# A change to a kernel

A Trainium2 kernel in Tile for eight cores. Each change is traced through the code before it is run; then its result is given, and at the end why.

## The inputs

From the reference program:

~~~python
kernel_name = 'mk_hybrid_d1_jaxref_r4_5baa11'
~~~

The reference program's inputs, by name, type and shape, before any split over the cores:

~~~text
L0_attn_a_x: bfloat16 [1, 4096, 256]
L0_attn_a_Wi: bfloat16 [256, 256]
L0_attn_a_bi: bfloat16 [256]
L0_attn_a_Wf: bfloat16 [256, 256]
L0_attn_a_bf: bfloat16 [256]
L0_attn_a_Wo: bfloat16 [256, 256]
L0_attn_a_bo: bfloat16 [256]
L0_attn_a_Ws: bfloat16 [256, 256]
L0_attn_a_bs: bfloat16 [256]
L0_attn_a_gamma: bfloat16 [256]
L0_attn_a_beta: bfloat16 [256]
L0_attn_b_Wq: bfloat16 [256, 256]
L0_attn_b_bq: bfloat16 [256]
L0_attn_b_Wk: bfloat16 [256, 256]
L0_attn_b_bk: bfloat16 [256]
L0_attn_b_Wv: bfloat16 [256, 256]
L0_attn_b_bv: bfloat16 [256]
L0_attn_b_Wo: bfloat16 [256, 256]
L0_attn_b_bo: bfloat16 [256]
L0_ffn_W_r: bfloat16 [256, 256]
L0_ffn_W_k: bfloat16 [256, 256]
L0_ffn_W_v: bfloat16 [256, 256]
L0_ffn_mu_r: bfloat16 [256]
L0_ffn_mu_k: bfloat16 [256]
~~~

## The kernel

This version passes the check below. Parts that the changes do not touch are left out, as marked.

~~~python
import numpy as np
import ml_dtypes
from contextlib import ExitStack
import concourse.bass as bass
from concourse import mybir
BF = mybir.dt.bfloat16
F32 = mybir.dt.float32
I32 = mybir.dt.int32
ACT = mybir.ActivationFunctionType
OP = mybir.AluOpType
AX = mybir.AxisListType
ENG = mybir.EngineType
GROUP = [list(range(8))]
S = 4096
D = 256
TL = 514
EPS = 1e-5
NEG = -30000.0
HALF = ((0, 257), (257, 514))
NB = 8
LAG = 3
GUARD = 4
SAFE = 65536.0
LOG_SET = "natural_log_exp_and_others"
SIG_SET = "sigmoid_and_others"
def input_shard_spec():
    return {"L0_attn_a_x": (None, ("core_a", "core_b", "hbm"), None)}
def window(ap, start, dims):
    return bass.AP(ap.tensor, ap.offset + start, [list(ap.ap[0])] + [list(d) for d in dims])
def const_tables():
    ident = np.eye(128, dtype=np.float32)
    k = np.arange(128)
    neg = np.where(k[:, None] < k[None, :], NEG, 0.0).astype(np.float32)
    sel = np.zeros((128, 32), np.float32)
    for s in range(8):
        sel[16 * s : 16 * s + 16, s] = 1.0
    on, off = ident - 1.0 / D, np.full((128, 128), -1.0 / D)
    table = np.concatenate([ident, on, off, on, np.full((128, 128), 1.0 / D), neg, sel], axis=1)
    core = np.zeros((8, 128, 9), np.float32)
    for r in range(8):
        if r:
            core[r, :, 0] = 1.0
            core[r, :, r] = 1.0
    rows = np.zeros((8, S), np.float32)
    rows[4:] = 1.0
    return table.astype(ml_dtypes.bfloat16), core, rows.astype(ml_dtypes.bfloat16)
def bank_stream():
    banks = []
    half = None
    for j in range(NB):
        o = 4 * j
        if j % 2:
# ... lines 53 to 56 left out
        if j % 2 == 0:
            banks.append([(j, o + 2, 256, 256, 0, True)])
            half = len(banks) - 1
    return banks
def kernel(tc, ins, outs):
    nc = tc.nc
# ... lines 63 to 68 left out
    pid = nc.sync.partition_id()
    pid_g = nc.gpsimd.partition_id()
    with ExitStack() as es:
        P = es.enter_context(tc.sbuf_pool(name="persist", bufs=1))
        xr = x[0, :, :]
        xt = P.tile([128, 4, 256], BF, name="xt")
        xh = P.tile([2, 256], BF, name="xh")
        ends = P.tile([2, 8, 256], BF, name="ends")
        for n in (2, 0):
            nc.sync.dma_start(out=xt[:, n : n + 2, :], in_=xr[128 * n : 128 * n + 256, :].rearrange("(n p) f -> p n f", p=128))
        cst = P.tile([128, 800], BF, name="cst")
# ... lines 80 to 85 left out
        def load_w(name, eng):
            t = P.tile([128, 2, 256], BF, name=name)
            eng.dma_start(out=t[:], in_=ins[name][:, :].rearrange("(t p) c -> p t c", p=128))
            return t
        def load_v(dst, i, name, perm):
            src = ins[name][:]
            if perm:
                src = src.rearrange("(s h a) -> h s a", h=2, a=16)
                dst = dst[2 * i : 2 * i + 2, :].rearrange("h (s a) -> h s a", a=16)
            else:
                src = src.rearrange("(h p) -> h p", p=128)
                dst = dst[2 * i : 2 * i + 2, :]
            nc.sync.dma_start(out=dst, in_=src)
        epst = P.tile([128, 1], F32, name="epst")
        nc.gpsimd.memset(epst[:], EPS)
        zero = P.tile([128, TL], F32, name="zero")
        nc.gpsimd.memset(zero[:], 0.0)
        zeros = P.tile([128, 32], BF, name="zeros")
        nc.gpsimd.memset(zeros[:], 0.0)
        wf = load_w("L0_attn_a_Wf", nc.scalar)
        nc.scalar.dma_start(out=cst[:], in_=table[:, :])
        wi = load_w("L0_attn_a_Wi", nc.scalar)
        ws = load_w("L0_attn_a_Ws", nc.gpsimd)
        vec_a = P.tile([8, 128], BF, name="vec_a")
        vec_b = P.tile([16, 128], BF, name="vec_b")
# ... lines 111 to 113 left out
        percore = P.tile([128, 9], F32, name="percore")
# ... lines 115 to 128 left out
        sg = P.tile([128, 8, 4], F32, name="sg")
        mg = P.tile([1, 8, 2], F32, name="mg")
        QT = P.tile([128, S], BF, name="QT")
        KT = P.tile([128, S], BF, name="KT")
        VT = P.tile([32, S], BF, name="VT")
        x2p = P.tile([128, 2, 8, 65], BF, name="x2p")
        RAW = P.tile([128, 1 + S], BF, name="raw")
        ATT = [P.tile([128, 8, 65], BF, name=f"att{g}") for g in range(NB)]
        fin_t = [P.tile([128, 8, 256], BF, name=f"fin{g}") for g in range(NB // 2)]
        FIN = [fin_t[j // 2][64 * (j % 2) : 64 * (j % 2) + 64, :, :] for j in range(NB)]
        VN = P.tile([128, 32, 2, 32], BF, name="VN")
        cc = es.enter_context(
            tc.collective(
                replica_groups=GROUP,
                shared_outs=[ends[:], sg[:], mg[:], QT[:], KT[:], VT[:], x2p[:]] + [t[:] for t in ATT] + [t[:] for t in fin_t],
                sems=10 + 2 * NB,
            )
        )
        sem_c, sem_m, sem_v, sem_x = cc.sems[:4]
        sem_qk = cc.sems[4:8]
        sem_e, sem_tail = cc.sems[8 + 2 * NB :]
        sem_a = cc.sems[8 : 8 + NB]
        sem_f = cc.sems[8 + NB : 8 + 2 * NB]
        inc = cc.remote_dma_broadcast_einops(ends[:], xt[126:128, 3, :], remote_sem=sem_e, repeat="R p f -> S p R f")
        cc.wait_inc(sem_e, inc, acquire=[ends[:]])
        idle = P.tile([128, 512], BF, name="idle")
# ... lines 155 to 159 left out
        W = es.enter_context(tc.sbuf_pool(name="weights", bufs=1))
        B = es.enter_context(tc.sbuf_pool(name="att", bufs=1))
        A = es.enter_context(tc.sbuf_pool(name="pre", bufs=1))
        with tc.psum_pool(name="prep", bufs=1) as PS, tc.manual_schedule(engines={ENG.PE, ENG.Activation, ENG.DVE}):
            used = {"mm": 0, "sm": 0}
            def slot(kind, n, k):
                k = used[kind] % n if k is None else k
                used[kind] = k + 1
                return f"{kind}{k}"
            def mm_tile(k=None):
                return PS.tile([128, 2, 512], F32, name="mm", tag=slot("mm", 3, k), bufs=1)
            def sm_tile(dt=F32, shape=(128, 512), k=None):
                return PS.tile(list(shape), dt, name="sm", tag=slot("sm", 2, k), bufs=1)
            def tt(out_, a, b, op, eng=None):
                (eng or nc.vector).tensor_tensor(out=out_, in0=a, in1=b, op=op)
            def keep_warm(n, t=None):
                t = sm_tile(k=0)[:] if t is None else t
                for _ in range(n):
                    nc.tensor.matmul(t, lhsT=idle[:, 0:128], rhs=idle[:], start=True, stop=True)
            keep_warm(11)
            st = A.tile([128, 5, 6], F32, name="st")
            mv = A.tile([128, 5, 2], F32, name="mv")
            xn_t = A.tile([128, 4, 256], BF, name="xn_t")
            xn_h = A.tile([2, 256], BF, name="xn_h")
            blocks = [(xt[:, n, :], xn_t[:, n, :], 128, n) for n in range(4)] + [(xh[:], xn_h[:], 2, 4)]
            lv = A.tile([128, 5], F32, name="lv")
            rs1 = A.tile([128, 5], F32, name="rs1")
            nc.scalar.preload_act_table_set(LOG_SET)
            def statistics(lo, hi, r):
                for src, _, _, n in sorted(blocks[lo:hi], key=lambda b: b[3] < 2):
                    nc.vector.bn_stats(out=st[:r, n, :], in_=src)
                for n in range(lo, hi):
                    nc.vector.bn_aggr(out=mv[:r, n, :], in_=st[:r, n, :])
                nc.scalar.activation(lv[:r, lo:hi], mv[:r, lo:hi, 1], ACT.Ln, bias=epst[:r])
                nc.scalar.activation(rs1[:r, lo:hi], lv[:r, lo:hi], ACT.Exp, scale=-0.5)
            statistics(0, 4, 128)
            nc.gpsimd.tensor_copy(xh[:, None, :], ends[:, bass.ds((pid_g + 7) % 8, 1), :])
            statistics(4, 5, 2)
            nc.scalar.preload_act_table_set(SIG_SET)
# ... lines 199 to 201 left out
            def to_channels(h, srcs):
                t = sm_tile(BF, (128, TL))
                for src, r, n in srcs:
                    c0 = 0 if n == 4 else 2 + 128 * n
                    nc.tensor.transpose(t[:, c0 : c0 + r], src[:, 128 * h : 128 * h + 128], ident[:r, :r])
                return t
            def vec_columns(vec, n, name):
                t = sm_tile(BF, (128, n))
                nc.tensor.transpose(t[:], vec[:], ident[:n, :n])
                v = W.tile([128, n], F32, name=name)
                nc.vector.tensor_copy(v[:], t[:])
                return v
            xnT = [A.tile([128, TL], BF, name=f"xnT{h}") for h in range(2)]
            tx = [to_channels(h, [(b[1], b[2], b[3]) for b in blocks]) for h in range(2)]
            nc.vector.tensor_copy(xnT[0][:], tx[0][:])
            nc.vector.tensor_copy(xnT[1][:], tx[1][:])
            VA = vec_columns(vec_a, 8, "VA")
            bias_i, bias_f, bias_o, bias_s = [[VA[:, 2 * i + m : 2 * i + m + 1] for m in range(2)] for i in range(4)]
            VB = W.tile([128, 16], F32, name="VB")
            om_t = W.tile([128, 4], F32, name="om")
            def gate(w, m, dst, bias, func, closed=None):
                t = mm_tile()
                for c, (lo, hi) in enumerate(HALF):
                    for kt in range(2):
                        nc.tensor.matmul(t[:, c, 0:257], lhsT=w[:, kt, 128 * m : 128 * m + 128], rhs=xnT[kt][:, lo:hi],
                                         start=kt == 0, stop=kt == 1 and (c == 1 or closed is None), skip_group_check=True)
                    if c == 0 and closed is not None:
                        nc.tensor.matmul(t[:, 0, 0:2], lhsT=ident, rhs=closed, start=False, stop=True, skip_group_check=True)
                nc.scalar.activation(dst[:].rearrange("p (c f) -> p c f", c=2), t[:, :, 0:257], func, bias=bias)
            pay = A.tile([128, 67], F32, name="pay")
            no_halo = A.tile([128, 2], BF, name="no_halo")
            tc.keep_in_program_order(
                nc.gpsimd.tensor_scalar(out=no_halo[:], in0=not_first.to_broadcast([128, 2]), scalar1=1e9, scalar2=-1e9,
                                        op0=OP.mult, op1=OP.add))
            gf, go, cum, hl = [], [], [], []
            for m in range(2):
                f_ = A.tile([128, TL], F32, name=f"f{m}")
                i_ = A.tile([128, TL], BF, name=f"i{m}")
                s_ = A.tile([128, TL], BF, name=f"s{m}")
                b_ = A.tile([128, TL], BF, name=f"b{m}")
                ch = A.tile([128, 2, TL], BF, name=f"ch{m}")
# ... lines 243 to 245 left out
                def decay_scan():
                    nc.vector.tensor_tensor_scan(out=ch[:, 0, :], data0=f_[:], data1=zero[:], initial=1.0,
                                                 op0=OP.mult, op1=OP.add)
                if m == 0:
                    decay_scan()
                else:
# ... lines 252 to 254 left out
                    tree = A.tile([128, 256], F32, name="tree")
                    tt(tree[:], f_[:, 0:256], f_[:, 256:512], OP.mult, nc.gpsimd)
                    tt(tree[:, 0:128], tree[:, 0:128], tree[:, 128:256], OP.mult, nc.gpsimd)
                    tt(tree[:, 0:64], tree[:, 0:64], tree[:, 64:128], OP.mult, nc.gpsimd)
                tt(b_[:], i_[:], s_[:], OP.mult)
                if m == 1:
# ... lines 261 to 275 left out
            for m in range(2):
                o_ = A.tile([128, TL], BF, name=f"o{m}")
                gate(wo, m, o_, bias_o[m], ACT.Sigmoid)
                oh = A.tile([128, TL], BF, name=f"oh{m}")
                p_ = A.tile([128, TL], BF, name=f"pp{m}")
                tt(oh[:], o_[:], hl[m], OP.mult)
                tc.keep_in_program_order(nc.gpsimd.tensor_tensor(out=p_[:], in0=o_[:], in1=cum[m], op=OP.mult))
                og.append(oh)
                pp.append(p_)
# ... lines 285 to 290 left out
            def transposed(w, t=None):
                t = sm_tile(BF, (128, 2, 256)) if t is None else t
                for kt in range(2):
                    for ot in range(2):
                        nc.tensor.transpose(t[:, kt, 128 * ot : 128 * ot + 128], w[:, ot, 128 * kt : 128 * kt + 128], ident)
                return t
            def wv_prep(t):
                wv_ = W.tile([128, 2, 256], BF, name="wv_t")
                nc.vector.tensor_copy(wv_[:], t[:])
                return wv_
            def qkv_prep(t, nm):
                wt = W.tile([128, 2, 2, 128], BF, name="at_" + nm)
                for kt in range(2):
                    nc.vector.tensor_copy(wt[:, kt, :, :].rearrange("p h (s a) -> p h s a", a=16),
                                          t[:, kt, :].rearrange("p (s h a) -> p h s a", h=2, a=16))
                return wt
            xb = []
            for h in range(2):
                t = to_channels(h, [(xt[:, n, :], 128, n) for n in range(4)] + [(xh[:], 2, 4)])
                xb_ = A.tile([128, TL], BF, name=f"xb{h}")
# ... lines 311 to 318 left out
            def mixed(nm, t, scaled):
                cur = W.tile([128, 2, 256], BF, name="w_cur_" + nm)
                prv = W.tile([128, 2, 256], BF, name="w_prev_" + nm)
                for kt in range(2):
                    for dst, by in ((cur, mu), (prv, om)):
                        scaled(dst[:, kt, :], t[:, kt, :], by[nm][kt])
                fw[nm] = (cur, prv)
            mixed(*ffn_t[0], lambda o, i, c: nc.scalar.activation(o, i, ACT.Copy, scale=c))
            xc1 = [mm_tile(1 + c) for c in range(2)]
            for c, (lo, hi) in enumerate(HALF):
# ... lines 329 to 337 left out
            ao_h = W.tile([128, 2, 256], BF, name="ao_h")
            for ot in range(2):
                tc.keep_in_program_order(
                    nc.gpsimd.tensor_copy(ao_h[:, ot, :].rearrange("p (h s a) -> p h s a", h=2, a=16),
                                          a_o[:, ot, :].rearrange("p (s h a) -> p h s a", h=2, a=16)))
            pre = A.tile([128, 2, 8], F32, name="prefix")
# ... lines 344 to 347 left out
            hin = A.tile([128, 2], F32, name="hin")
            nc.vector.tensor_reduce(out=hin[:], in_=pre[:], axis=AX.X, op=OP.add)
            cenh = A.tile([128, 2, 256], BF, name="cenh")
# ... lines 351 to 361 left out
            def centre_add(t, src, lo, hi, first, end):
                for m in range(2):
                    for kt in range(2):
                        nc.tensor.matmul(t[:, m, 0 : hi - lo], lhsT=cen[0 if kt == m else 1], rhs=src[kt][:, lo:hi],
                                         start=first and kt == 0, stop=end and kt == 1, skip_group_check=True)
            def centred(parts, lo, hi, t):
                for i, src in enumerate(parts):
                    centre_add(t, src, lo, hi, i == 0, i == len(parts) - 1)
                return t
            def squares(t, n):
                sq = A.tile([128, 2, 257], BF, name="sq", tag="sq", bufs=2)
                nc.scalar.activation(sq[:, :, 0:n], t[:, :, 0:n], ACT.Square)
                return sq
            def inv_std(sq, n, var):
                for kt in range(2):
                    nc.tensor.matmul(var[:, 0:n], lhsT=avg, rhs=sq[:, kt, 0:n], start=kt == 0, stop=kt == 1)
                l_ = A.tile([128, 257], F32, name="lnv", tag="lnv", bufs=2)
                nc.scalar.activation(l_[:, 0:n], var[:, 0:n], ACT.Ln, bias=epst[:])
                rstd = A.tile([128, 257], F32, name="rstd", tag="rstd", bufs=2)
                nc.scalar.activation(rstd[:, 0:n], l_[:, 0:n], ACT.Exp, scale=-0.5)
                return rstd
            g_ = A.tile([128, 2, TL], BF, name="g")
            x1 = A.tile([128, 2, TL], BF, name="x1")
            xn1 = A.tile([128, 2, TL], BF, name="xn1")
# ... lines 386 to 393 left out
            for m in range(2):
                tt(x1[:, m, :], g_[:, m, :], xb[m][:], OP.add, nc.gpsimd)
            sq3 = [squares(xc3[c], 257) for c in range(2)]
            rs_3 = [inv_std(sq3[c], 257, sm_tile(k=c)) for c in range(2)]
# ... lines 398 to 406 left out
            FH = ((1, 257), (257, 514))
            ka = A.tile([128, 2, TL], BF, name="ka")
            rr = A.tile([128, 2, TL], BF, name="rr")
            uu = A.tile([128, 2, TL], BF, name="uu")
            x2 = A.tile([128, 2, TL], BF, name="x2")
            nc.gpsimd.memset(x2[:, :, 0:1], 0.0)
            x4a = sm_tile(k=0)[:].rearrange("p (m f) -> p m f", m=2)
            x4b = mm_tile(2)
            xc4 = [[t[:, m, 0:n] for m in range(2)] for t, n in ((x4a, 256), (x4b, 257))]
            def centre4(src, c, first):
                lo, hi = FH[c]
                for m in range(2):
                    for kt in range(2):
                        nc.tensor.matmul(xc4[c][m], lhsT=cen[0 if kt == m else 1], rhs=src[:, kt, lo:hi],
                                         start=first and kt == 0 and m <= c, stop=not first and kt == 1, skip_group_check=True)
            for c in (1, 0):
                centre4(x1, c, True)
            def shifted(nm, lo, hi):
                t = mm_tile(0 if nm == "k" else 1)
                for m in range(2):
                    for i, (w, d) in enumerate(((fw[nm][0], 0), (fw[nm][1], 1))):
                        for kt in range(2):
                            nc.tensor.matmul(t[:, m, 0 : hi - lo], lhsT=w[:, kt, 128 * m : 128 * m + 128],
                                             rhs=xn1[:, kt, lo - d : hi - d], start=i + kt == 0, stop=i + kt == 2)
                return t
            tv = [sm_tile(k=1)[:].rearrange("p (m f) -> p m f", m=2), None]
            def keyed(c):
                lo, hi = FH[c]
                n = hi - lo
                tk = shifted("k", lo, hi)
                rk = A.tile([128, 2, 257], BF, name="rk", tag="rk", bufs=2)
                nc.scalar.activation(rk[:, :, 0:n], tk[:, :, 0:n], ACT.Relu)
                tt(ka[:, :, lo:hi], rk[:, :, 0:n], rk[:, :, 0:n], OP.mult)
            def received(c):
                lo, hi = FH[c]
                tr = shifted("r", lo, hi)
                nc.scalar.activation(rr[:, :, lo:hi], tr[:, :, 0 : hi - lo], ACT.Sigmoid)
            def valued(c):
                lo, hi = FH[c]
                if c == 1:
                    tv[1] = mm_tile(0)
                for m in range(2):
                    for kt in range(2):
                        nc.tensor.matmul(tv[c][:, m, 0 : hi - lo], lhsT=wv_t[:, kt, 128 * m : 128 * m + 128],
                                         rhs=ka[:, kt, lo:hi], start=kt == 0, stop=kt == 1, skip_group_check=True)
                tt(uu[:, :, lo:hi], rr[:, :, lo:hi], tv[c][:, :, 0 : hi - lo], OP.mult)
# ... lines 453 to 459 left out
            sq4 = [A.tile([128, 2, 257], BF, name="sq", tag="sq", bufs=2) for c in range(2)]
# ... lines 461 to 464 left out
            for m in range(2):
                tt(x2[:, m, 1:TL], uu[:, m, 1:TL], x1[:, m, 1:TL], OP.add, nc.gpsimd)
            rs_4 = [inv_std(sq4[0], 256, sm_tile(k=1)), inv_std(sq4[1], 257, mm_tile(1)[:, 0, :])]
            xn2 = A.tile([128, 2, TL], BF, name="xn2")
# ... lines 469 to 472 left out
            qkv = A.tile([128, 3, 2, 512], BF, name="qkv")
            def project(parts):
                steps = [(p, kt) for p in parts for kt in range(2)]
                if parts[0][:2] == (0, 0):
                    steps.sort(key=lambda s: s[1])
                for (i, h, t), kt in steps:
                    nc.tensor.matmul(t, lhsT=(at_q, at_k, at_v)[i][:, kt, h, :], rhs=xn2[:, kt, 2:514], start=kt == 0,
                                     stop=kt == 1)
                for i, h, t in parts:
                    if (i, h) in ((1, 0), (0, 1), (2, 1)):
                        nc.scalar.activation(qkv[:, i, h, :], t, ACT.Identity, bias=bqkv[i][h])
                    else:
                        nc.vector.tensor_scalar(out=qkv[:, i, h, :], in0=t, scalar1=bqkv[i][h], scalar2=None, op0=OP.add)
            def send_qkv(i, h, lo, sem):
                return cc.remote_dma_broadcast_einops(
                    (QT, KT, VT)[i][lo : lo + 16, :].rearrange("a (r f) -> a r f", r=8), qkv[:, i, h, :],
                    remote_sem=sem, rearrange="R (S a) f -> S a R f")
            spots = [sm_tile(k=1), mm_tile(0), mm_tile(1), mm_tile(2)]
            for h in range(2):
                project([(i, h, spots[2 * h + i][:, 0, :] if h + i else spots[0][:]) for i in range(2)])
                inc = sum(send_qkv(i, h, 1 + 32 * h, sem_qk[h]) for i in range(2))
                rows = slice(32 * h, 32 * h + 32)
                cc.wait_inc(sem_qk[h], inc, acquire=[QT[rows, :], KT[rows, :]])
            def square(i, h):
                c0 = 1 + 512 * (2 * i + h)
                if h == 0:
                    nc.scalar.activation(RAW[:, c0 : c0 + 512], qkv[:, i, h, :], ACT.Square)
                else:
                    tt(RAW[:, c0 : c0 + 512], qkv[:, i, h, :], qkv[:, i, h, :], OP.mult)
            for i in range(2):
                square(i, 0)
            project([(2, 0, sm_tile(k=0)[:]), (2, 1, spots[2][:, 1, :])])
            for i in range(2):
                square(i, 1)
        with tc.psum_pool(name="attp", bufs=1, reuse_waits="tile") as PS, \
                tc.manual_schedule(engines={ENG.PE, ENG.Activation, ENG.DVE, ENG.Pool}):
            bank = PS.tile([128, 512], F32, name="post")
            turn = [0]
            def post_area(n):
                turn[0] ^= 1
                return bank[:, 256 * turn[0] : 256 * turn[0] + n]
            stream = bank_stream()
            order = [(h, h + 2 * (bi % 2), b) for bi, b in enumerate(stream) for h in range(2)]
            order[:6] = sorted(order[:6], key=lambda e: e[0])
            groups = [order[i : i + 3] for i in range(0, len(order), 3)]
            last = {}
            for i, (_, _, b) in enumerate(order):
                for seg in b:
                    last[seg[0]] = i
            av = {}
            started = set()
            pending = []
            def scores(grp, t=None):
                if t is None:
                    t = PS.tile([128, 3, 512], F32, name="sc", tag="sc", bufs=2)
                for i, (h, rg, b) in enumerate(grp):
                    if grp in groups[:4]:
                        rg = h
                    for j, kb, q0, w, col, masked in b:
                        nc.tensor.matmul(t[:, i, col : col + w], lhsT=KT[32 * rg : 32 * rg + 17, 128 * kb : 128 * kb + 128],
                                         rhs=QT[32 * rg : 32 * rg + 17, 512 * j + q0 : 512 * j + q0 + w],
                                         start=True, stop=True, skip_group_check=True)
                return t
            def exps(grp, t, p=None):
                n = len(grp)
                if p is None:
                    p = B.tile([128, 3, 512], BF, name="pexp", tag="pexp", bufs=7)
                flat_p, flat_t = [a[:].rearrange("p b f -> p (b f)") for a in (p, t)]
                cuts = [0, 512 * n] if grp is not groups[-1] else [0, 512 * n - 256, 512 * n]
                for c0, c1 in zip(cuts, cuts[1:]):
                    nc.scalar.activation(flat_p[:, c0:c1], flat_t[:, c0:c1], ACT.Exp, scale=0.25)
                for i, (h, rg, b) in enumerate(grp):
                    for j, kb, q0, w, col, masked in b:
                        if masked:
                            nc.gpsimd.affine_select(out=p[:, i, col : col + 128], in_=p[:, i, col : col + 128],
                                                    pattern=[[1, 128]], compare_op=OP.is_ge, fill=0.0, base=0,
                                                    channel_multiplier=-1)
                return p
            def value(j, rg, begin, lhs, q0, w, rhs):
                nc.tensor.matmul(av[j][32 * rg : 32 * rg + 32, q0 : q0 + w], lhsT=lhs, rhs=rhs,
                                 start=begin, stop=False, skip_group_check=True, tile_position=(0, 32 * rg))
            def bank_values(h, rg, b, p, i):
                todo = [(h, rg, i, seg, p) for seg in b]
                while todo:
                    h, rg, i, seg, pt = todo.pop(0)
                    (j, kb, q0, w, col, masked) = seg
                    if w < 512 and (j, rg) not in started:
                        rg = (rg + 2) % 4
                        if (j, rg) not in started:
                            pending.append((h, rg, i, seg, pt))
                            continue
                    if j not in av:
                        av[j] = PS.tile([128, 512], F32, name="av", tag="av", bufs=1)
                        if j == 0:
                            for r in (2, 3):
                                started.add((j, r))
                                value(j, r, True, zeros[:], 0, 512, pt[:, i, 0:512])
                    first = (j, rg) not in started
                    if b is order[-1][2] and h == order[-1][0]:
                        assert w == 512 and {(j, rg), (j, (rg + 2) % 4)} <= started
                        for g, c, n in ((rg, 0, 256), (rg, 256, 128), ((rg + 2) % 4, 384, 128)):
                            value(j, g, False, VN[:, kb, h, :], c, n, pt[:, i, c : c + n])
                        continue
                    value(j, rg, first, VN[:, kb, h, :], q0, w, pt[:, i, col : col + w])
                    if first:
                        started.add((j, rg))
                        todo += [s for s in pending if s[3][0] == j and s[0] == h]
                        pending[:] = [s for s in pending if not (s[3][0] == j and s[0] == h)]
            def newton(v, n):
                y = B.tile([128, n], F32, name="ny", tag="ny", bufs=2)
                a = B.tile([128, n], F32, name="na", tag="na", bufs=2)
                ti_ = B.tile([128, n], I32, name="ni", tag="ni", bufs=2)
                nc.vector.tensor_scalar(out=ti_[:], in0=v.bitcast(I32), scalar1=1, scalar2=None, op0=OP.logical_shift_right)
                nc.vector.tensor_scalar(out=y[:].bitcast(I32), in0=ti_[:], scalar1=-1.0, scalar2=float(0x5F3759DF),
                                        op0=OP.mult, op1=OP.add)
                for _ in range(2):
                    yield None
                    nc.vector.tensor_tensor(out=a[:], in0=y[:], in1=y[:], op=OP.mult)
                    nc.vector.scalar_tensor_tensor(out=a[:], in0=a[:], scalar=-0.5, in1=v, op0=OP.mult, op1=OP.mult)
                    nc.vector.scalar_tensor_tensor(out=y[:], in0=a[:], scalar=1.5, in1=y[:], op0=OP.add, op1=OP.mult)
                yield y
            def sb(name, dims, dt):
                return B.tile([128] + list(dims), dt, name=name, tag=name, bufs=3)
            def token_major(t, terms):
                for i, (lhs, rhs) in enumerate(terms):
                    for m in range(2):
                        nc.tensor.matmul(t[64 * m : 64 * m + 64, :], lhsT=lhs(m), rhs=rhs(m), start=i == 0,
                                         stop=i == len(terms) - 1, skip_group_check=True, tile_position=(0, 64 * m))
            late = []
            def post(j):
                final = j == NB - 1
                lo, hi = 1 + 512 * j, 513 + 512 * j
                if final:
                    nc.scalar.activation(RAW[:, lo:hi], av[j][:], ACT.Copy)
                else:
                    nc.vector.tensor_copy(RAW[:, lo:hi], av[j][:])
                inc = cc.remote_dma_broadcast_einops(ATT[j][:], window(RAW[:], lo - 1, [[64, 8], [1, 65]]),
                                                     remote_sem=sem_a[j], rearrange="R (x a) S f -> S (R a) x f",
                                                     sizes={"x": 8})
                cc.wait_inc(sem_a[j], inc, acquire=[ATT[j][:]])
                if final:
                    late.pop()(nc.gpsimd)
                    wide = [PS.tile([128, 3, 512], F32, name="sc", tag="sc", bufs=2) for _ in range(2)]
                    last_av = PS.tile([128, 512], F32, name="av", tag="av", bufs=1)
                    spots = [wide[0][:, 0, :], bank[:, 0:256], bank[:, 256:512], wide[1][:, 0, :], last_av[:], wide[0][:, 1, :]]
                def areas(*widths):
                    if final:
                        return [spots.pop(0)[:, 0:n] for n in widths]
                    t = post_area(sum(widths))
                    at = [sum(widths[:i]) for i in range(len(widths))]
                    return [t[:, a : a + n] for a, n in zip(at, widths)]
                yield 3, 1500
                sm = sb("sm", (2, 2, 65), F32)
                for n in (1, 0):
                    if final:
                        nc.vector.tensor_tensor(out=sm[:, :, n, :], in0=ATT[j][:, n:4:2, :], in1=ATT[j][:, 4 + n : 8 : 2, :],
                                                op=OP.add)
                if not final:
                    nc.vector.tensor_tensor(out=sm[:].rearrange("p h n f -> p (h n) f"), in0=ATT[j][:, 0:4, :],
                                            in1=ATT[j][:, 4:8, :], op=OP.add)
                rec = sb("rec", (2, 65), F32)
                if final:
                    lg = sb("lg", (2, 65), F32)
                    nc.scalar.activation(lg[:], sm[:, :, 1, :], ACT.Ln)
                    nc.scalar.activation(rec[:], lg[:], ACT.Exp, scale=-1.0)
                else:
                    nc.vector.reciprocal(rec[:], sm[:, :, 1, :])
                o = sb("o", (2, 65), BF)
                nc.vector.tensor_tensor(out=o[:], in0=sm[:, :, 0, :], in1=rec[:], op=OP.mult)
                yield 3, 600, True
                (pc,) = areas(130)
                pc = pc.rearrange("p (m f) -> p m f", m=2)
                for m in range(2):
                    nc.tensor.matmul(pc[:, m, :], lhsT=ident, rhs=x2c[:, m, j, :], start=m == 0, stop=False,
                                     skip_group_check=True)
                for m in range(2):
                    for h in range(2):
                        nc.tensor.matmul(pc[:, m, :], lhsT=woc[:, h, 128 * m : 128 * m + 128], rhs=o[:, h, :],
                                         start=False, stop=h == 1, skip_group_check=True)
                sq = sb("sqp", (2, 65), BF)
                if final:
                    xcs = pc
                    nc.scalar.activation(sq[:], pc, ACT.Square)
                else:
                    xcs_t = sb("xcs", (2, 65), F32)
                    nc.vector.tensor_copy(xcs_t[:], pc)
                    xcs = xcs_t[:]
                    nc.vector.tensor_tensor(out=sq[:], in0=xcs, in1=xcs, op=OP.mult)
                def residual(po):
                    token_major(po, [(lambda m: x2b[:, m, j, 1:65], lambda m: ident)]
                                + [(lambda m, h=h: o[:, h, 1:65], lambda m, h=h: wot[:, h, 128 * m : 128 * m + 128])
                                   for h in range(2)])
                if final:
                    (po,) = areas(128)
                    residual(po)
                yield 2, 600, True
                (var,) = areas(65)
                for kt in range(2):
                    nc.tensor.matmul(var, lhsT=avg, rhs=sq[:, kt, :], start=kt == 0, stop=kt == 1)
                vs = sb("vs", (65,), F32)
                if final:
                    rstd_t = sb("rstd", (65,), F32)
                    nc.scalar.activation(vs[:], var, ACT.Ln, bias=epst[:])
                    nc.scalar.activation(rstd_t[:], vs[:], ACT.Exp, scale=-0.5)
                    nc.scalar.preload_act_table_set(SIG_SET)
                    rstd = rstd_t[:]
                else:
                    nc.vector.tensor_scalar(out=vs[:], in0=var, scalar1=EPS, scalar2=None, op0=OP.add)
                    for root in newton(vs[:], 65):
                        if root is None:
                            yield 1, 800
                    rstd = root[:]
                xn3 = sb("xn3", (2, 65), BF)
                nc.vector.tensor_tensor(out=xn3[:], in0=xcs, in1=rstd[:, None, :].to_broadcast([128, 2, 65]), op=OP.mult)
                if j == 0:
                    nc.vector.tensor_scalar(out=xn3[:, :, 0:1], in0=xn3[:, :, 0:1], scalar1=not_first, scalar2=None,
                                            op0=OP.mult)
                yield 2, 500, True
                (tk,) = areas(128)
                tk = tk.rearrange("p (m f) -> p m f", m=2)
                for m in range(2):
                    for i in range(2):
                        for kt in range(2):
                            nc.tensor.matmul(tk[:, m, :], lhsT=fw["k"][i][:, kt, 128 * m : 128 * m + 128],
                                             rhs=xn3[:, kt, 1 - i : 65 - i], start=i + kt == 0, stop=i + kt == 2,
                                             skip_group_check=True)
                rk3 = sb("rk3", (2, 64), BF)
                ka3 = sb("ka3", (2, 64), BF)
                nc.vector.tensor_scalar(out=rk3[:], in0=tk, scalar1=0.0, scalar2=None, op0=OP.max)
                nc.vector.tensor_tensor(out=ka3[:], in0=rk3[:], in1=rk3[:], op=OP.mult)
                yield 1, 300, True
                (tr,) = areas(128)
                token_major(tr, [(lambda m, i=i, kt=kt: xn3[:, kt, 1 - i : 65 - i],
                                  lambda m, i=i, kt=kt: fw["r"][i][:, kt, 128 * m : 128 * m + 128])
                                 for i in range(2) for kt in range(2)])
                rg_ = sb("rgate", (128,), F32)
                if final:
                    nc.scalar.activation(rg_[:], tr, ACT.Sigmoid)
                else:
                    cl = sb("cl", (128,), F32)
                    nc.vector.tensor_scalar(out=cl[:], in0=tr, scalar1=-80.0, scalar2=None, op0=OP.max)
                    ex = sb("ex", (128,), F32)
                    yield 1, 0
                    nc.scalar.activation(ex[:], cl[:], ACT.Exp, scale=-1.0)
                yield 3, 1100
                if not final:
                    nc.vector.tensor_scalar(out=ex[:], in0=ex[:], scalar1=1.0, scalar2=None, op0=OP.add)
                    nc.vector.reciprocal(rg_[:], ex[:])
                yield 1, 700, True
                if final:
                    (tv,) = areas(128)
                else:
                    tv, po = areas(128, 128)
                    residual(po)
                token_major(tv, [(lambda m, kt=kt: ka3[:, kt, :], lambda m, kt=kt: wv_t[:, kt, 128 * m : 128 * m + 128])
                                 for kt in range(2)])
                uu3 = sb("uu3", (128,), F32)
                nc.vector.tensor_tensor(out=uu3[:], in0=rg_[:], in1=tv, op=OP.mult)
                fin = sb("fin", (128,), BF)
                nc.vector.tensor_tensor(out=fin[:], in0=po, in1=uu3[:], op=OP.add)
                if final:
                    for p, sem in ((0, sem_f[j]), (32, sem_tail)):
                        rows = FIN[j][p : p + 32, :, :]
                        inc = sum(cc.remote_dma_broadcast_einops(rows[:, :, 128 * m : 128 * m + 128],
                                                                 fin[64 * m + p : 64 * m + p + 32, :], remote_sem=sem,
                                                                 repeat="R p f -> S p R f") for m in range(2))
                        cc.wait_inc(sem, inc, acquire=[rows])
                    for p, eng in ((0, nc.sync), (32, nc.sync)):
                        eng.dma_start(out=out[0, 512 * j : 512 * j + 512, :].rearrange("(r i) f -> i r f", r=8)[p : p + 32],
                                      in_=FIN[j][p : p + 32, :, :])
                    return
                inc = cc.remote_dma_broadcast_einops(FIN[j].rearrange("p r (m f) -> p r m f", m=2), fin[:],
                                                     remote_sem=sem_f[j], repeat="R (m p) f -> S p R m f", sizes={"m": 2})
                cc.wait_inc(sem_f[j], inc, acquire=[FIN[j]])
                def store(eng):
                    eng.dma_start(out=out[0, 512 * j : 512 * j + 512, :].rearrange("(r i) f -> i r f", r=8), in_=FIN[j])
                if j == NB - 2:
                    late.append(store)
                else:
                    store(nc.sync)
            x2b = B.tile([128, 2, 8, 65], BF, name="x2b")
            x2c = B.tile([128, 2, 8, 65], BF, name="x2c")
            wot = W.tile([128, 2, 256], BF, name="wot")
            woc = W.tile([128, 2, 256], BF, name="woc")
            def prepare():
                t = post_area(256).bitcast(BF).rearrange("p (k f) -> p k f", k=2)
                for kt in range(2):
                    for ot in range(2):
                        nc.tensor.transpose(t[:, kt, 128 * ot : 128 * ot + 128], ao_h[:, ot, 128 * kt : 128 * kt + 128], ident)
                nc.vector.tensor_copy(wot[:], t)
                ws_ = W.tile([128, 2], F32, name="wo_sum")
                nc.vector.tensor_reduce(out=ws_[:], in_=wot[:], axis=AX.X, op=OP.add)
                nc.vector.tensor_scalar(out=ws_[:], in0=ws_[:], scalar1=-1.0 / D, scalar2=None, op0=OP.mult)
                for h in range(2):
                    nc.vector.tensor_scalar(out=woc[:, h, :], in0=wot[:, h, :], scalar1=ws_[:, h : h + 1], scalar2=None,
                                            op0=OP.add)
                yield 1, 800
                for m in range(2):
                    nc.vector.tensor_scalar(out=x2b[:, m, :, :], in0=x2p[:, m, :, :], scalar1=bo2[m], scalar2=None, op0=OP.add)
                for q0, q1 in ((0, 3), (3, 6), (6, 8)):
                    for m in range(2):
                        yield (1 if q0 == 0 or m else q0), 350, True
                        t = post_area(65 * (q1 - q0))
                        for kt in range(2):
                            nc.tensor.matmul(t, lhsT=cen[0 if kt == m else 1],
                                             rhs=x2b[:, kt, q0:q1, :].rearrange("p a b -> p (a b)"),
                                             start=kt == 0, stop=kt == 1)
                        nc.vector.tensor_copy(x2c[:, m, q0:q1, :].rearrange("p a b -> p (a b)"), t)
            agenda = []
            def advance(gen, step, done):
                stage = next(gen, None)
                if stage is not None:
                    wait = min(stage[0], 2) if last[NB - 2] < done else stage[0]
                    agenda.append((step + wait, stage[1], stage[2:], gen))
            def norms():
                sqn = RAW[:, 1:2049].rearrange("p (i h f) -> p i h f", i=2, h=2)
                for i in range(2):
                    for h in range(2):
                        rg = 2 * i + h
                        nc.tensor.matmul(bank[32 * rg : 32 * rg + 32, :], lhsT=sel, rhs=sqn[:, i, h, :], start=True,
                                         stop=True, skip_group_check=True, tile_position=(0, 32 * rg))
                nc.vector.tensor_reduce(out=m1[:], in_=bank[:], axis=AX.X, op=OP.max)
                yield
                t = bank[0:1, 0:64].bitcast(BF)
                nc.tensor.transpose(t, m1[:], ident)
                nc.vector.tensor_reduce(out=m2[:], in_=t.rearrange("p (i f) -> p i f", i=2), axis=AX.X, op=OP.max)
                inc = cc.remote_dma_broadcast_einops(mg[:], m2[:], remote_sem=sem_m,
                                                     repeat="R p f -> S p R f")
                cc.wait_inc(sem_m, inc, acquire=[mg[:]])
            def true_max(work):
                for i in range(2):
                    nc.vector.tensor_reduce(out=mk[:, i : i + 1], in_=work[i][:], axis=AX.XY, op=OP.max)
                with tc.For_i(0, 32, 1) as qt:
                    for h in range(2):
                        rows = slice(32 * h, 32 * h + 17)
                        nc.vector.tensor_copy(qk_t[rows, 0, :], QT[rows, bass.ds(qt * 128, 128)])
                        nc.vector.tensor_copy(qk_t[rows, 1, :], KT[rows, bass.ds(qt * 128, 128)])
                        q = qk_t[rows, 0, :]
                        own = slice(32 * h, 32 * h + 32)
                        nc.vector.tensor_copy(hot[own, :], ident[0:32, bass.ds(qt, 1)])
                        for part in range(3):
                            t = work[part % 2]
                            for i in range(3):
                                c = 3 * part + i
                                if c < 8:
                                    nc.tensor.matmul(t[:, i, :], lhsT=q, rhs=KT[rows, 512 * c : 512 * c + 512],
                                                     start=True, stop=False, skip_group_check=True)
                                    nc.tensor.matmul(t[:, i, :].rearrange("p (b f) -> p b f", f=128),
                                                     lhsT=hot[own, :].to_broadcast([32, 128]),
                                                     rhs=negm[own, 32 * h + 4 * c + 1 : 32 * h + 4 * c + 5, None].to_broadcast([32, 4, 128]),
                                                     start=False, stop=True, skip_group_check=True)
                                else:
                                    d = t[:, i, 0:128]
                                    nc.tensor.matmul(d, lhsT=q, rhs=qk_t[rows, 1, :],
                                                     start=True, stop=False, skip_group_check=True)
                                    nc.tensor.matmul(d, lhsT=ident, rhs=negm, start=False, stop=True,
                                                     skip_group_check=True)
                            seen = t[:].rearrange("p i f -> p (i f)")[:, 0 : 1536 if part < 2 else 1152]
                            nc.vector.tensor_reduce(out=mk[:, part : part + 1], in_=seen, axis=AX.X, op=OP.max)
                        nc.vector.tensor_reduce(out=mq[:, h, bass.ds(qt, 1)], in_=mk[:, 0:3], axis=AX.X, op=OP.max)
                t = bank[0:64, 0:64].bitcast(BF)
                nc.tensor.transpose(t, mq[:].rearrange("p h q -> p (h q)"), ident)
                nc.vector.tensor_scalar(out=shift[:], in0=t, scalar1=-1.0, scalar2=None, op0=OP.mult)
                for h in range(2):
# ... lines 837 to 839 left out
            m1 = B.tile([128, 1], BF, name="m1")
            m2 = B.tile([1, 2], F32, name="m2")
            m3 = B.tile([1, 2], F32, name="m3")
            flag = B.tile([1, 1], I32, name="flag")
            qk_t = B.tile([64, 2, 128], BF, name="qk_t")
            hot = B.tile([64, 1], BF, name="hot")
            mk = B.tile([128, 3], F32, name="mk")
            mq = B.tile([128, 2, 32], BF, name="mq")
            shift = B.tile([64, 128], BF, name="shift")
# ... lines 849 to 868 left out
            def value_rows(g):
                t = post_area(256).bitcast(BF).rearrange("p (k h a) -> p k h a", h=2, a=16)
                for kb in range(16):
                    k0 = (16 * g + kb) * 128
                    nc.tensor.transpose(t[:, kb, :, :].rearrange("p h a -> p (h a)"), VT[:, k0 : k0 + 128], ident[:32, :32])
                nc.vector.tensor_copy(VN[:, 16 * g : 16 * g + 16, :, 0:16], t)
# ... lines 875 to 883 left out
            while step < len(groups) + LAG or agenda or ready:
                if step == GUARD:
                    nc.vector.tensor_reduce(out=m3[:], in_=mg[:].rearrange("p r i -> p i r"), axis=AX.X, op=OP.max)
                    nc.vector.tensor_scalar(out=flag[:], in0=m3[:, 0:1], scalar1=m3[:, 1:2], scalar2=SAFE,
                                            op0=OP.mult, op1=OP.is_gt)
# ... lines 889 to 925 left out
~~~

## The check

Each version is built for the chip and then run in the instruction-level simulator with its race detector on. The run must end, and the outputs must be finite and agree with the reference within bounds. A version can fail by a data race, a semaphore race, a deadlock, NaN or inf, wrong values, a read of memory that it has not written, or a refusal by the build. The simulator fills memory that was never written with NaN and refuses most reads of bytes that still belong to an earlier tile. Tile gives a tile its slot at its first write; tiles of one tag take their slots in the order in which the code first writes them, while other ready work may be reordered; a deadlock over slots is found when the kernel is built.

## Change 1, to the kernel above

~~~diff
--- before.py
+++ after.py
@@ -592,13 +592,15 @@
                     nc.vector.scalar_tensor_tensor(out=y[:], in0=a[:], scalar=1.5, in1=y[:], op0=OP.add, op1=OP.mult)
                 yield y
             def sb(name, dims, dt):
-                return B.tile([128] + list(dims), dt, name=name, tag=name, bufs=3)
+                return B.tile([128] + list(dims), dt, name=name, tag=name, bufs=4 if name in ("o", "ka3", "cl", "ex", "rgate") else 3)
             def token_major(t, terms):
                 for i, (lhs, rhs) in enumerate(terms):
                     for m in range(2):
                         nc.tensor.matmul(t[64 * m : 64 * m + 64, :], lhsT=lhs(m), rhs=rhs(m), start=i == 0,
                                          stop=i == len(terms) - 1, skip_group_check=True, tile_position=(0, 64 * m))
             late = []
+            euler = W.tile([128, 16], F32, name="euler")
+            nc.gpsimd.memset(euler[:], float(np.e))
             def post(j):
                 final = j == NB - 1
                 lo, hi = 1 + 512 * j, 513 + 512 * j
@@ -710,10 +712,15 @@
                     nc.scalar.activation(rg_[:], tr, ACT.Sigmoid)
                 else:
                     cl = sb("cl", (128,), F32)
-                    nc.vector.tensor_scalar(out=cl[:], in0=tr, scalar1=-80.0, scalar2=None, op0=OP.max)
+                    nc.vector.tensor_scalar(out=cl[:], in0=tr, scalar1=-1.0, scalar2=80.0, op0=OP.mult, op1=OP.min)
                     ex = sb("ex", (128,), F32)
                     yield 1, 0
-                    nc.scalar.activation(ex[:], cl[:], ACT.Exp, scale=-1.0)
+                    if 2 <= j < NB - 3:
+                        for c in range(0, 128, 16):
+                            nc.gpsimd.tensor_tensor(out=ex[:, c : c + 16], in0=euler[:], in1=cl[:, c : c + 16], op=OP.pow)
+                            yield 2, 0
+                    else:
+                        nc.scalar.activation(ex[:], cl[:], ACT.Exp)
                 yield 3, 1100
                 if not final:
                     nc.vector.tensor_scalar(out=ex[:], in0=ex[:], scalar1=1.0, scalar2=None, op0=OP.add)
~~~

### Trace

1. The hunks, in the diff's order.
 - `sb`: tags "o", "ka3", "cl", "ex", "rgate" go from 3 to 4 slots in pool B; other tags keep 3.
 - `euler`: a new [128, 16] fp32 tile in pool W, filled once by a Pool memset.
 - `cl`: was max(tr, -80); becomes min(-tr, 80), read from the PSUM area `tr`.
 - `ex`: for j = 2, 3, 4 (`2 <= j < NB - 3`, NB = 8) eight Pool `pow` instructions on 16 columns each, every one followed by `yield 2, 0`; for other non-final j the ScalarE Exp loses `scale=-1.0`. No semaphore, einops string or matmul changes.

2. Values. Before: ex = exp(-max(tr, -80)), and -max(tr, -80) equals min(-tr, 80). DVE applies mult by -1.0 first, then min with 80.0, so the new `cl` already holds the negated clamp and `nc.scalar.activation(ex[:], cl[:], ACT.Exp)` without a scale matches. The final post takes the Sigmoid branch and touches neither. In the pow branch `in0=euler`, `in1=cl`: if the base is in0, the result is e to the cl. The operand order fits a power of e; the reverse, cl to the e, would be NaN for negative cl. Base in0 and exponent in1 is the ordinary reading of in0 op in1.

3. Range. The largest exponent is 80, and e^80 is about 5.5e34, below the fp32 maximum. A very negative exponent goes to 0, then `ex + 1.0` is 1 and the reciprocal is 1. The error from rounding e to fp32 is at most about 80 times a half-ulp relative, some 5e-6, far below the bf16 rounding of `fin`. No inf arises here.

4. Legality of the pow. Are all three operands in memory that Pool reaches? `ex`, `euler` and `cl` are tiles of W and B, both SBUF pools; in a pow post `tr` in PSUM is read only by DVE. The Trainium skill's PSUM page bars GpSimd from PSUM, and nothing here breaks that. Shapes are [128, 16] in all three; all fp32; each slice starts at a multiple of 64 bytes. Whether the GpSimd tensor_tensor accepts `pow` is something the Trainium skill does not say; it remains an open risk, though the printed lines show nothing against it.

5. Coverage. `range(0, 128, 16)` gives c = 0, 16, ..., 112. First trip writes columns 0:16, a middle one (c = 64) 64:80, the last 112:128; together all 128. `euler` has exactly 16 columns, written by the memset before any `post` generator can run. The DVE `ex + 1.0` comes in code after the last pow, so the read of `ex[:]` finds every byte written, and Tile adds the Pool-to-DVE wait. Pool reads `cl` over the same partitions that DVE wrote; consecutive Pool instructions write disjoint columns and none reads another's output, so the skill's caution that Pool instructions are no barrier between Q7 cores has no reader here to harm.

6. PSUM areas across the new yields. Could `post_area`, which alternates two halves of one bank, be overwritten while a long-suspended post still needs its half? `tr` is consumed by the `cl` instruction (in code before `yield 1, 0`). `tv, po = areas(128, 128)` are allocated after the pow stage, and consumed by `uu3` and `fin` with no yield between. No area lives across a pow yield.

7. Which tiles do live across it? `o` (read in `residual(po)`), `ka3` (read in the `tv` products), `cl` and `ex`. `xn3` has its last reader in the `tr` products, before the stage. `rg_` is created before but first written at the reciprocal, after. `uu3` and `fin` come later; `sm`, `rec`, `sqp`, `xcs`, `vs`, `rk3` and Newton's tiles are finished. Exactly the crossing tags, plus rgate, got the fourth slot.

8. Are four slots enough, or does a later post's first write come, in code order, before an earlier post's last read? bank_stream is partly left out, so the count is an estimate from the causal widths: post j needs about 4j + 2.5 banks, two heads, three entries a group. Cumulative banks 9, 19.5, 34, 52.5, 75, 101.5, 132 for j = 1..7 place the last groups near 6, 13, 23, 35, 50, 68, 88. With LAG = 3, starts are near 9, 16, 26, 38, 53, 71, 91.
 Waits up to the first pow: 3+3+2+1+1+2+1+1 = 14. The pow stage adds 8 × 2 = 16, then 3 + 1. So a pow post lasts about 34 steps against 18.
 Post 2: 16 to 50. Post 3: 26 to 60. Post 4: 38 to 72. Post 5: 53 to 71.
 Writing `o` for post 6 (about 74) needs post 2's (50) released; for post 7 (about 93), post 3's (60). For `cl`, post 6 at about 84 is later still. By this count at most three of posts 2 to 5 overlap, so by it neither 3 nor 4 slots would run out. The agenda's exact picking is in lines left out, but the margins are twenty steps or more.

9. Overtaking: post 5 (Exp) may write `rgate` before post 4. The slot order follows the code's write order, so post 5 simply takes the earlier slot; with four slots nothing waits in a circle. `fin_t[2]` is shared by posts 4 and 5, but they use partition halves 0–63 and 64–127, with separate `sem_f[4]` and `sem_f[5]`; their order does not matter.

10. `late.pop()` in the final post needs post 6's `late.append(store)` first. Post 6 is outside the pow range (6 is not below 5), starts near 71 as post 4 is ending, and with waits capped at 2 ends near 86, before post 7's first resume near 94. The added delay does not reach it by this count.

11. Pool neighbours. The pow instructions share Pool's order with `affine_select`. Each pow waits for a DVE `cl` traced at least one step earlier, and no masked `pexp` waits on anything later in code; all edges run forward. Each yield gives a two-field tuple or more, so `stage[0]`, `stage[1]`, `stage[2:]` in `advance` hold.

12. Space: one more o (260 B), ka3 (256 B), cl, ex and rgate (512 B each), plus 64 B for euler: about 2.1 KB. The total cannot be formed from the printed lines, and the growth is small.

13. Weighing. No race, slot cycle or value fault was found. The riskiest new access is the DVE read of `ex[:]` after eight separate Pool writes, closed by `for c in range(0, 128, 16)` covering all columns and by the read's place after the loop. What remains is the acceptance of `pow` on Pool (a refusal) and unseen agenda lines. The forecast is a pass.

Verdict before the run: it passes the check (chance of passing: 80 in 100).

### Result

The version passed the check.

## Why change 1 passed

A near version deadlocked:

~~~text
concourse.bass_interp.DeadlockException: Deadlock detected!
Tile o_1611 (needed by I-1612, InstTensorTensor from kernel.py::643) is waiting for a slot of tag 'o' (without tag= or offset=, a tile's tag is its name) of pool 'att' (bufs=4); all of that tag's slots are held by o_1009, o_1041, o_1208, o_1411.
If the tiles on a line above must be live at the same time, raise bufs= for their tag or give some of them another tag.
Core 0, ins I-1635, InstTensorScalarPtr from kernel.py::715 deadlocked waiting for instruction I-1612, InstTensorTensor from kernel.py::643 to start in instruction I-1635
[cut]
~~~

From that version to this one:

~~~diff
--- before.py
+++ after.py
@@ -716,5 +716,5 @@
                     ex = sb("ex", (128,), F32)
                     yield 1, 0
-                    if j < NB - 3:
+                    if 2 <= j < NB - 3:
                         for c in range(0, 128, 16):
                             nc.gpsimd.tensor_tensor(out=ex[:, c : c + 16], in0=euler[:], in1=cl[:, c : c + 16], op=OP.pow)
~~~

The riskiest place is tag "o" (`bufs=4`). Each post but the final one writes `o` after its first yield and last reads it in `residual(po)`, after the stage that fills `ex`. Where that stage uses `pow`, the eight `yield 2, 0` keep it 16 steps longer. In `manual_schedule` the DVE runs in code order, so a write of `o` lacking a slot stops every later DVE instruction. If the `residual(po)` that would free a slot stands later in code, its PE products in `bank` wait for DVE reads of that bank that are now stopped, and the circle closes.

The line that keeps it right is `if 2 <= j < NB - 3:`. Posts 0 and 1 take the single Exp and give back their slots early. Only posts 2, 3 and 4 linger.

The near version has `if j < NB - 3:`, so posts 0 to 4 all linger. Its message shows `o_1611` wanting a fifth slot while `o_1009`, `o_1041`, `o_1208` and `o_1411` hold four; likely posts 0 to 3 hold and post 4 asks. I-1635, the `cl` write, waits for I-1612, the `o` multiply.

By the trace's way of counting, which puts the start of post 0 near 5, post 0 would end near 5 + 34 = 39 and post 4 writes `o` near 41, too thin once the unseen agenda delays a resume. With Exp post 0 ends near 5 + 18 = 23.

The rule, that a tile waits for a free slot of its tag, comes from the message.

On a chip. No chip run of this version is shown, and a pass in the simulator leaves that open.

The trace in hindsight. The forecast was right. Steps 7 and 8 decided it: which tags cross the pow stage, and how many posts overlap.

Step 8 is false in "the margins are twenty steps or more". It compared only posts 6 and 7; post 4 (41) against post 0 (23) has 18, the pair on which the near version most likely broke.

Step 10 is false in "before post 7's first resume near 94". `late.pop()` stands before `yield 3, 1500`, so it runs at the start, near 91, still after 86.

The pass settles that the builder accepts `pow` on Pool, its operand order, and the space. Steps 8 and 10 rested on left-out bank_stream and agenda lines.

To carry over. When a change lengthens a generator's stage by extra yields, count for each tag read after that stage how many generators are live at every first write, including the earliest ones, which start closest together. Compare that count with `bufs=`.
